# A change to a kernel

A Trainium2 kernel in raw Bass. Each change is traced through the code before it is run; then its result is given, and at the end why.

## The inputs

The reference program's inputs, by name, type and shape:

~~~text
L0_attn_hidden_states: float32 [2, 512, 512]
L0_attn_w_q: float32 [512, 4096]
L0_attn_w_k: float32 [512, 1024]
L0_attn_w_v: float32 [512, 1024]
L0_attn_w_o: float32 [4096, 512]
L0_ffn_codebook: float32 [8192, 8]
L0_ffn_idx_gate: int32 [1376, 64]
L0_ffn_idx_up: int32 [1376, 64]
L0_ffn_idx_down: int32 [512, 172]
L1_attn_qkv_w: float32 [12288, 512]
L1_attn_out_w: float32 [512, 4096]
L1_attn_gate_w: float32 [4096, 512]
L1_attn_norm_w: float32 [4096]
L1_ffn_w_gate: int32 [1376, 512]
L1_ffn_w_up: int32 [1376, 512]
L1_ffn_w_down: int32 [512, 1376]
L1_ffn_scale_gate: float32 []
L1_ffn_scale_up: float32 []
L1_ffn_scale_down: float32 []
~~~

## The kernel

This version passes the check below. Parts that the changes do not touch are left out, as marked.

~~~python
from contextlib import ExitStack
import concourse.bass as bass
from concourse import mybir
F32 = mybir.dt.float32
F32R = mybir.dt.float32r
I32 = mybir.dt.int32
BF16 = mybir.dt.bfloat16
F16 = mybir.dt.float16
AX = mybir.AxisListType
U32 = mybir.dt.uint32
ALU = mybir.AluOpType
ACT = mybir.ActivationFunctionType
P = 128
TOK = 1024
SEQ = 512
TILES = TOK // P
D = 512
KB = D // P
# ... lines 19 to 21 left out
FF = 1376
FT = (FF + P - 1) // P
# ... lines 24 to 31 left out
PIECES = [(0, [(0, q) for q in range(4)]),
# ... lines 33 to 35 left out
S_AT = [(2, 256), (2, 0), (1, 0), (0, 0)]
# ... lines 37 to 105 left out
def build(nc, x, w_q, w_k, w_v, w_o, codebook, idx, qkv_w, out_w, gate_w, norm_w, decay,
          wf_gate, wf_up, wf_down, scales, out, wdram, phases="ABCD"):
    ctx = ExitStack()
    with ctx:
        def sb(name, shape, dt=F32):
            return ctx.enter_context(nc.sbuf_tensor(name, shape, dt))
        def sem(name):
            return ctx.enter_context(nc.semaphore(name))
        acc = sb("acc", [P, TILES, D])
        x_hi = sb("x_hi", [P, KB, TOK], F32R)
        x_lo = sb("x_lo", [P, KB, TOK], F32R)
        identity = sb("identity", [P, P])
        mask = sb("mask", [P, SEQ])
        eps = sb("eps", [P, 1])
# ... lines 120 to 128 left out
        stats = sb("stats", [P, TILES, 6])
        mean_var = sb("mean_var", [P, TILES, 2])
        deviation = sb("deviation", [P, TILES])
        rstd = sb("rstd", [P, TILES])
        banks = [ctx.enter_context(nc.psum_tensor(f"bank{i}", [P, 512], F32)) for i in range(8)]
        def arenas(name, r_cols, f_cols, h_cols=0):
            stack = ExitStack()
            def cutter(arena, total):
                at = [0]
# ... lines 138 to 152 left out
            if h_cols:
                halves = [stack.enter_context(nc.sbuf_tensor(f"{t}_{name}", [P, h_cols], dt))
                          for t, dt in (("bf16", BF16), ("fp16", F16))]
                return cutter(rounded, r_cols), cutter(plain, f_cols), [cutter(h, h_cols) for h in halves], stack.close
            return cutter(rounded, r_cols), cutter(plain, f_cols), stack.close
        consts_ready = sem("consts_ready")
        may_load = sem("may_load")
# ... lines 160 to 218 stand in the diff
                    for i in range(TILES):
# ... lines 220 to 230 stand in the diff
            e.dma_start(codes_at[:, k, :].bitcast(I32), idx[bass.ts(t, 1), k, :, :].rearrange("a p c -> (a p) c")
                        ).then_inc(loaded[k], 16)
        def start_sync(e):
            if "B" in phases:
                load_idx(e, 0, 0, first_idx_loaded)
                load_idx(e, 1, 0, first_idx_loaded)
            e.dma_start(acc[:], x.rearrange("(t p) d -> p t d", p=P)).then_inc(x_loaded, 16)
        const_step = sem("const_step")
        zeroed = sem("zeroed")
        def start_vector(e):
            e.memset(identity[:], 0.0).then_inc(zeroed, 1)
            e.memset(mask[:], 0.0).then_inc(zeroed, 1)
            e.memset(eps[:], EPS).then_inc(zeroed, 1)
            e.memset(stats[:, 0, 0:1], 0.0).then_inc(zeroed, 1)
        def start_gpsimd(e):
            e.wait_ge(zeroed, 4)
            e.affine_select(out=identity[:], in_=identity[:], compare_op=ALU.not_equal, fill=1.0, base=0,
# ... lines 248 to 253 left out
                   allow_small_or_imprecise_dtypes=True).then_inc(const_step, 1)
            e.wait_ge(const_step, 4)
            e.memset(stats[:, 0, 0:1], 0.0).then_inc(consts_ready, 1)
# ... lines 257 to 263 stand in the diff
            return e.matmul(out_ap, l_lo, r_hi, start=False, stop=stop)
        if "A" in phases:
            cut_r, cut_f, close = arenas("a", 27136, 8736)
            W_SHAPE = {"k": (KB, P), "v": (KB, P), "q": (KB, GROUP * P), "o": (GROUP, D)}
# ... lines 268 to 271 left out
            v_hi, v_lo = cut_r(TILES, P), cut_r(TILES, P)
# ... lines 273 to 289 left out
            w_loaded = {k: sem(f"w{k}_loaded") for k in "kvqo"}
            w_hi_done = {k: sem(f"w{k}_hi_done") for k in "kvqo"}
            w_ready = {k: sem(f"w{k}_ready") for k in "kvqo"}
            unit_made, unit_hi, unit_out = sem("unit_made"), sem("unit_hi"), sem("unit_out")
            scores_made, masked, neg_done = sem("scores_made"), sem("masked"), sem("neg_done")
            exp_done, inv_done, probs_ready = sem("exp_done"), sem("inv_done"), sem("probs_ready")
            t_made, t_hi, t_out = sem("t_made"), sem("t_hi"), sem("t_out")
            pv_made, pv_hi, pv_out = sem("pv_made"), sem("pv_hi"), sem("pv_out")
            S_BANK, T_BANK, O_BANK, U_BANK = 0, 3, 5, 6
# ... lines 299 to 335 left out
            def a_tensor(e):
# ... lines 337 to 365 left out
                def run(g, first, last, tail=False):
                    for item, seen, base, plan, n in where(g, first, last, tail):
                        k = item[0]
                        if cnt.kind(item) == "unit":
                            u = seen["unit"]
                            if not (first and u <= 2):
                                e.wait_ge(unit_out, base["unit"] + u - 2)
# ... lines 373 to 378 left out
                            if k == "X":
                                e.wait_ge(unit_out, unit_number(plan, base, ("V", item[1])))
# ... lines 381 to 386 left out
                        elif k == "S":
                            s = item[1]
                            b = s // GROUP
                            e.wait_ge(unit_out, unit_number(plan, base, ("Q", s)))
                            if not (first and s == 0):
                                e.wait_ge(masked, (g * 8 + s) * QT)
                            for q in range(QT):
                                bank, at = S_AT[q]
# ... lines 395 to 412 left out
                        elif k == "PV":
# ... lines 414 to 417 left out
                            if piece == 0:
                                if s == 0:
                                    e.wait_ge(unit_out, unit_number(plan, base, ("X", 1)))
# ... lines 421 to 432 left out
            def a_scalar(e):
# ... lines 434 to 446 left out
                def run(g, first, last, tail=False):
                    for item, seen, base, plan, n in where(g, first, last, tail):
                        k = item[0]
                        if k in ("K", "Q", "X"):
# ... lines 451 to 453 left out
                            if k == "K":
# ... lines 455 to 457 left out
                                e.activation(k_hi[:, r], bank[:], ACT.Copy).then_inc(unit_hi, 1)
                            elif k == "Q":
# ... lines 460 to 462 left out
                                e.activation(q_hi[:, s % 2, :], bank[:], ACT.Copy, scale=SCALE).then_inc(unit_hi, 1)
                            else:
# ... lines 465 to 467 left out
                                e.activation(v_hi[:, r, :], bank[:].rearrange("p (a b) -> p a b", b=P),
                                             ACT.Copy).then_inc(unit_hi, 1)
                        elif k == "E":
# ... lines 471 to 473 left out
                            for q in range(QT):
                                c = slice(P_AT[q], P_AT[q] + (q + 1) * P)
                                e.activation(probs[:, s % 2, c], probs[:, s % 2, c], ACT.Exp,
                                             bias=neg_max[:, s % 2, q:q + 1],
                                             accum_out=row_sum[:, s % 2, q:q + 1]).then_inc(exp_done, 1)
                        elif k == "T":
                            s, piece = item[1:]
                            G = g - 1 if s == 7 else g
                            at, blocks = PIECES[piece]
# ... lines 483 to 486 left out
                            e.activation(pt_hi[:, at:at + w], banks[T_BANK + (3 * s + piece) % 2][:, 0:w],
                                         ACT.Copy).then_inc(t_hi, 1)
                        elif k == "PV" and item[2] == 2:
# ... lines 490 to 496 left out
                            e.activation(at_hi[:, b, h, :], banks[O_BANK][:], ACT.Copy).then_inc(pv_hi, 1)
# ... lines 498 to 504 left out
            def a_vector(e):
                def prep(k, g, part):
                    e.wait_ge(w_hi_done[k], g * W_PARTS[k] + part + 1)
                    e.tensor_tensor(w_part(w_lo[k], k, part), w_part(stage[k], k, part),
                                    w_part(w_hi[k], k, part).bitcast(F32), ALU.subtract).then_inc(w_ready[k], 1)
                def run(g, first, last, tail=False):
                    n_hi = 0
                    for item, seen, base, plan, n in where(g, first, last, tail):
                        k = item[0]
                        if k == "V":
                            e.wait_ge(unit_made, base["unit"] + seen["unit"])
                            e.tensor_copy(v_whole[:, item[1], :], banks[U_BANK + (seen["unit"] - 1) % 2][:]
                                          ).then_inc(unit_out, 1)
                        elif k in ("K", "Q", "X"):
# ... lines 519 to 521 left out
                            if k == "K":
                                r = slice(item[1] * SEQ, (item[1] + 1) * SEQ)
                                e.tensor_tensor(k_lo[:, r], bank[:], k_hi[:, r].bitcast(F32),
                                                ALU.subtract).then_inc(unit_out, 1)
                            elif k == "Q":
                                s = item[1]
                                e.scalar_tensor_tensor(out=q_lo[:, s % 2, :], in0=bank[:], scalar=SCALE,
                                                       in1=q_hi[:, s % 2, :].bitcast(F32), op0=ALU.mult,
                                                       op1=ALU.subtract).then_inc(unit_out, 1)
                            else:
                                r = slice(item[1] * 4, item[1] * 4 + 4)
                                e.tensor_tensor(v_lo[:, r, :], bank[:].rearrange("p (a b) -> p a b", b=P),
                                                v_hi[:, r, :].bitcast(F32), ALU.subtract).then_inc(unit_out, 1)
                        elif k == "O":
                            t = item[1] * 4 + item[2]
                            e.wait_ge(unit_made, base["unit"] + seen["unit"])
                            e.tensor_tensor(acc[:, t, :], acc[:, t, :], banks[U_BANK + (seen["unit"] - 1) % 2][:],
                                            ALU.add).then_inc(unit_out, 1)
                        elif k == "S":
# ... lines 541 to 546 left out
                            for q in range(QT):
                                bank, at = S_AT[q]
# ... lines 549 to 553 left out
                            e.tensor_scalar(neg_max[:, s % 2, :], row_max[:, s % 2, :], -1.0, None,
                                            ALU.mult).then_inc(neg_done, 1)
                        elif k == "N":
# ... lines 557 to 559 left out
                            e.reciprocal(row_inv[:, s % 2, :], row_sum[:, s % 2, :]).then_inc(inv_done, 1)
# ... lines 561 to 566 left out
                        elif k == "T":
                            s, piece = item[1:]
                            G = g - 1 if s == 7 else g
                            at, blocks = PIECES[piece]
                            w = len(blocks) * P
                            e.wait_ge(t_hi, (G * 8 + s) * 3 + piece + 1)
                            e.tensor_tensor(pt_lo[:, at:at + w], banks[T_BANK + (3 * s + piece) % 2][:, 0:w],
                                            pt_hi[:, at:at + w].bitcast(F32), ALU.subtract).then_inc(t_out, 1)
                        elif k == "PV" and item[2] == 2:
# ... lines 576 to 579 left out
                            e.tensor_tensor(at_lo[:, b, h, :], banks[O_BANK][:], at_hi[:, b, h, :].bitcast(F32),
                                            ALU.subtract).then_inc(pv_out, 1)
                        elif k == "W":
# ... lines 583 to 588 left out
                run(KV_HEADS, False, False, True)
            engines["sync"].append(a_sync)
            engines["scalar"].append(a_scalar)
# ... lines 592 to 599 stand in the diff
            N_CODES = D // CODE
            paced = sem("paced")
            IN_FLIGHT = 8
            def gather_gpsimd(e):
# ... lines 604 to 607 left out
                def body(t, first, last):
                    m = FLAST if last else P
                    for k in range(2):
# ... lines 611 to 618 left out
                        for c in range(N_CODES):
                            if c == 0:
                                e.tensor_tensor(pool_pace[:, k:k + 1], eps[0:1, :], eps[0:1, :],
                                                ALU.add).then_inc(paced, 1)
# ... lines 623 to 625 left out
                            if c == IN_FLIGHT:
# ... lines 627 to 630 left out
                                elif not first:
# ... lines 632 to 634 left out
                        write(1, t)
                body(0, True, False)
                with e.Fori(1, FT - 1) as t:
# ... lines 638 to 644 stand in the diff
                cut_r, cut_f, close = arenas(name, 10240, 5120)
            g_hi, g_lo = cut_r(2, KB, P), cut_r(2, KB, P)
            u_hi, u_lo = cut_r(2, KB, P), cut_r(2, KB, P)
            d_hi, d_lo = cut_r(2, D), cut_r(2, D)
            h_hi, h_lo = cut_r(2, TOK), cut_r(2, TOK)
            stage = [cut_f(3, D), cut_f(3, D)]
            gate = cut_f(2, SEQ)
            inner = cut_f(2, SEQ)
            if coded:
# ... lines 654 to 668 left out
                pick = {k: sem(f"pick_{k}") for k in
# ... lines 670 to 672 left out
            G_BANK, U_BANK, D_BANK, T_BANK, D_RING = 0, 2, 4, 6, 4
            s = {k: sem(f"{name}_{k}") for k in
# ... lines 675 to 686 left out
            def is_int(t, v):
                return isinstance(t, int) and t == v
            def late(n, k):
                return not isinstance(n, int) or n >= k
            def sync(e):
                def load(t, par, m):
                    rows = t * P if isinstance(t, int) else e.snap(t * P)
                    tiles2 = t * 2 if isinstance(t, int) else e.snap(t * 2)
                    now = t if isinstance(t, int) else e.snap(t)
                    whole_tiles, left, so_far = (v if isinstance(t, int) else e.snap(v) for v in
                                                 ((t + 1) * 16, (t - 1) * 3, t * per_load))
# ... lines 698 to 704 stand in the diff
                        for k in range(1 if is_int(t, FT - 1) else 2):
                            e.wait_ge(written[k], whole_tiles)
                        e.sem_inc(may_load, 1)
                    if not (isinstance(t, int) and t < 2):
                        e.wait_ge(s["w_made"] if coded else s["w_ready"], left)
# ... lines 710 to 716 stand in the diff
                        n = 1 if is_int(t, FT - 1) else 2
                        e.dma_start(stage[par][:, 0:n, :], wdram[bass.ds(tiles2, n), :, :].rearrange("k p c -> p k c")
                                    ).then_inc(done, 16)
                        if is_int(t, FT - 1):
# ... lines 721 to 723 left out
                    for k, w in enumerate((wf_gate, wf_up)):
                        e.dma_start(stage[par][:, k, :].rearrange("p (a b) -> p a b", a=KB)[:, :, 0:m].bitcast(I32),
                                    w.rearrange("(c p) n -> p c n", p=P)[:, :, bass.ds(rows, m)]).then_inc(done, 16)
                    e.dma_start(stage[par][0:m, 2, :].bitcast(I32), wf_down[bass.ds(rows, m), :]).then_inc(done, 16)
# ... lines 728 to 734 stand in the diff
            per_load = 16 if coded else 48
            def dest(k, par, lo):
                return {0: (g_hi, g_lo), 1: (u_hi, u_lo), 2: (d_hi, d_lo)}[k][lo][:, par]
# ... lines 738 to 741 left out
            def source(k, par, m):
                b = banks[T_BANK + (par + k) % 2][:] if coded else stage[par][:, k, :].bitcast(I32)
                return width(k, m, b if k == 2 else b.rearrange("p (a b) -> p a b", a=KB))
# ... lines 745 to 750 left out
            def tensor(e):
                def turn(k, t, par, m):
# ... lines 753 to 758 left out
                    if k < 2 and late(t, 2):
                        e.wait_ge(s["down_out"], (t if is_int(t, FT - 1) else t - 1) * TILES)
# ... lines 761 to 809 left out
                def up(t, par, m, half, matrices=(0, 1)):
                    r = slice(half * SEQ, (half + 1) * SEQ)
                    for k in matrices:
                        hi, lo, bank, made, out_ = ((g_hi, g_lo, G_BANK, "g_made", "silu_done"),
# ... lines 814 to 818 left out
                        if not coded and not is_int(t, 0):
                            e.wait_ge(s[out_], t * 2 + half - 1)
# ... lines 821 to 824 left out
                def down_tile(t, par, m, i):
                    if i == 0:
                        e.wait_ge(s["w_ready"], t * 3 + 3)
                    if i == 0 or (is_int(t, FT - 1) and i == TILES // 2):
                        e.wait_ge(s["h_ready"], t * 2 + (1 if is_int(t, FT - 1) and i == 0 else 2))
                    if coded and i == T_BANK - D_BANK:
                        e.wait_ge(s["w_ready"], t * 3 + (3 if isinstance(t, int) and t >= FT - 2 else 6))
                    if not (is_int(t, 0) and i < D_RING):
                        e.wait_ge(s["down_out"], t * TILES + i + 1 - D_RING)
                    r = slice(i * P, (i + 1) * P)
                    three(e, banks[D_BANK + i % D_RING][:], h_hi[0:m, par, r], h_lo[0:m, par, r], d_hi[0:m, par, :],
                          d_lo[0:m, par, :], True, True).then_inc(s["down_made"], 1)
# ... lines 837 to 839 left out
                def body(t, par, m):
                    nxt = next_of(t, par, m)
                    if coded and not nxt:
                        up(t, par, m, 0, (0,))
                        up(t, par, m, 1, (0,))
                        turn(1, t, par, m)
                        turn(2, t, par, m)
                        up(t, par, m, 0, (1,))
                        up(t, par, m, 1, (1,))
                        return
# ... lines 850 to 862 stand in the diff
            def scalar(e):
                def part(k, t, par, m):
                    if coded:
                        e.wait_ge(s["w_made"], t * 3 + k + 1)
                    elif k == 0:
                        e.wait_ge(s["loaded"], (t + 1) * per_load)
                    if not (isinstance(t, int) and t < 2):
                        if k < 2:
                            e.wait_ge(s["u_made"], (t - 1) * 2)
                        else:
                            e.wait_ge(s["down_made"], (t - 1) * TILES)
                    e.activation(width(k, m, dest(k, par, 0)), source(k, par, m), ACT.Copy,
                                 scale=1.0 if coded else scale_of(k, m)).then_inc(s["w_hi_done"], 1)
                def silu(t, par, m, half):
                    e.wait_ge(s["g_made"], t * 2 + half + 1)
                    if not is_int(t, 0):
                        e.wait_ge(s["inner_done"], t * 2 + half - 1)
                    e.activation(gate[0:m, half, :], banks[G_BANK + half][0:m, :], ACT.Silu).then_inc(s["silu_done"], 1)
                def high(t, par, m, half):
                    e.wait_ge(s["inner_done"], t * 2 + half + 1)
                    if not (isinstance(t, int) and t < 2):
                        e.wait_ge(s["down_made"], (t - 1) * TILES)
                    r = slice(half * SEQ, (half + 1) * SEQ)
                    e.activation(h_hi[0:m, par, r], inner[0:m, half, :], ACT.Copy).then_inc(s["h_hi_done"], 1)
# ... lines 887 to 893 left out
                def body(t, par, m):
# ... lines 895 to 916 left out
                    if nxt and coded:
                        spread_copies(nxt[0], range(2, ROUNDS))
                        part(0, *nxt)
                        if not is_int(nxt[0], FT - 1):
                            part(1, *nxt)
                    elif nxt:
                        part(2, *nxt)
                e.wait_ge(ready, 1)
                if not coded:
                    e.wait_ge(s["scales_loaded"], 16)
                else:
# ... lines 928 to 934 stand in the diff
                    e.scalar_tensor_tensor(out=width(k, m, dest(k, par, 1)), in0=source(k, par, m),
                                           scalar=1.0 if coded else scale_of(k, m),
                                           in1=width(k, m, dest(k, par, 0)).bitcast(F32), op0=ALU.mult,
                                           op1=ALU.subtract).then_inc(s["w_ready"], 1)
                def mult(t, par, m, half):
                    e.wait_ge(s["silu_done"], t * 2 + half + 1)
                    e.wait_ge(s["u_made"], t * 2 + half + 1)
                    if not is_int(t, 0):
                        e.wait_ge(s["h_ready"], t * 2 + half - 1)
                    e.tensor_tensor(inner[0:m, half, :], gate[0:m, half, :], banks[U_BANK + half][0:m, :],
                                    ALU.mult).then_inc(s["inner_done"], 1)
                def low(t, par, m, half):
                    r = slice(half * SEQ, (half + 1) * SEQ)
# ... lines 948 to 960 stand in the diff
                    for n in range(3):
                        flat = parts[n].rearrange("p a b -> p (a b)")
                        e.tensor_copy(flat, left).then_inc(pick["book_part"], 1)
                        e.wait_ge(pick["book_part"], 2 * n + 1)
                        if n < 2:
                            e.tensor_tensor(rest[:, n, :], left, flat, ALU.subtract).then_inc(pick["book_part"], 1)
# ... lines 967 to 983 left out
                def gather(t, par, lows=None):
# ... lines 985 to 992 left out
                    def take(q):
# ... lines 994 to 1003 left out
                        e.tensor_reduce(down_rows[:, q * w:(q + 1) * w].rearrange("p (g k) -> p g k", g=ROUND),
                                        masked_f[:, q % 2, :].rearrange("p (g l k) -> p g k l", g=ROUND, l=LO),
                                        AX.X, ALU.add).then_inc(pick["reduced"], 1)
                    for q in range(2):
                        hot(q)
                        if lows is not None:
# ... lines 1010 to 1016 stand in the diff
                        if q >= ROUNDS - 2 and not is_int(t, FT - 1):
                            part(q - (ROUNDS - 2), t, par, P)
                    if is_int(t, FT - 1):
                        add(t - 1)
                        part(0, t, par, P)
                def body(t, par, m):
                    nxt = next_of(t, par, m)
                    if nxt and coded:
# ... lines 1025 to 1047 left out
                    if not is_int(t, 0):
                        add(t - 1)
                    if nxt:
                        part(2, *nxt)
                if coded:
                    e.tensor_copy(identity_h, identity[:])
                    split_book()
                    split_codes(0)
                    gather(0, 0)
# ... lines 1057 to 1073 stand in the diff
            cut_r, cut_f, close = arenas("c", 14848, 13600)
            LIN = "kqvgo"
            c_stage = {k: cut_f(KB, P) for k in "kqvg"} | {"o": cut_f(D)}
            c_hi = {k: cut_r(KB, P) for k in "kqvg"} | {"o": cut_r(D)}
            c_lo = {k: cut_r(KB, P) for k in "kqvg"} | {"o": cut_r(D)}
            gate_f = cut_f(2, SEQ)
            whole = {k: cut_f(SEQ) for k in "kqv"}
            k_h, k_l, q_h, q_l = (cut_r(2, SEQ) for _ in range(4))
# ... lines 1082 to 1086 left out
            proj = cut_f(TILES, D)
            dec_stage, dec = cut_f(SEQ + 2), cut_f(SEQ + 2)
            rms, rms_inv, ones = cut_f(TILES), cut_f(TILES), cut_f(2)
# ... lines 1090 to 1092 left out
            c = {k: sem(f"c_{k}") for k in
# ... lines 1094 to 1097 left out
            c_loaded = {k: sem(f"c_w{k}_loaded") for k in LIN}
            c_hi_done = {k: sem(f"c_w{k}_hi_done") for k in LIN}
            c_ready = {k: sem(f"c_w{k}_ready") for k in LIN}
# ... lines 1101 to 1108 left out
            def c_sync(e):
# ... lines 1110 to 1118 left out
                }
                def load(h):
                    now = h if isinstance(h, int) else e.snap(h)
# ... lines 1122 to 1128 stand in the diff
                        e.wait_ge(c["dec_ready"], now)
                        e.sem_inc(may_load, 1)
                    e.dma_start(dec_stage[:, 0:SEQ], decay[bass.ds(now, 1), :, :].rearrange("a p n -> (a p) n")
# ... lines 1132 to 1137 left out
            def c_tensor(e):
                def chunk(j):
                    return slice(j * P, (j + 1) * P)
                def unit(k, n, b, h):
# ... lines 1142 to 1144 left out
                    if late(n * 4 + i, 2):
                        e.wait_ge(c["unit_out"], n * 4 + i - 1)
# ... lines 1147 to 1151 left out
                def turn_values(m):
                    e.wait_ge(c["unit_out"], m * 4 + 3)
# ... lines 1154 to 1167 left out
                def values(m):
# ... lines 1169 to 1173 left out
                    for j in range(CHUNKS):
                        cols = slice(PT_AT[j], PT_AT[j] + (QT - j) * P)
# ... lines 1176 to 1178 left out
                def out_tile(o, head, p, i):
                    if i == 0:
                        e.wait_ge(c["y_ready"], o + 1)
                        e.wait_ge(c_ready["o"], head + 1)
                    if late(o * 4 + i, 1):
# ... lines 1184 to 1189 stand in the diff
                        turn_values(m)
# ... lines 1191 to 1196 stand in the diff
                            scores(m, 1 - b)
                        if attend and k == "v":
                            values(m)
# ... lines 1200 to 1206 stand in the diff
                e.wait_ge(c["sq_done"], STEPS)
                for i in range(TILES):
# ... lines 1209 to 1211 left out
            def c_scalar(e):
                def prep(k, h):
# ... lines 1214 to 1219 left out
                    e.activation(c_hi[k], c_stage[k], ACT.Copy).then_inc(c_hi_done[k], 1)
                def unit(k, n, b):
# ... lines 1222 to 1230 left out
                    e.activation(dst, banks[U + i % 2][:], ACT.Sigmoid if k == "g" else ACT.Silu
                                 ).then_inc(c["unit_out"], 1)
                    if k in "kq":
                        hi = {"k": k_h, "q": q_h}[k][:, b, :]
                        e.wait_ge(c["unit_out"], n * 4 + i + 1)
                        if late(n, 2):
                            e.wait_ge(c["s_made"], (n - 1) * 3)
                        e.activation(hi, dst, ACT.Copy).then_inc(c["part_hi"], 1)
                def values_high(m):
# ... lines 1240 to 1242 left out
                    e.activation(v_h, banks[V_B][:].rearrange("p (a b) -> p a b", a=CHUNKS),
                                 ACT.Copy).then_inc(c["v_hi"], 1)
                def scores_high(m):
                    for i, (at, w, blocks) in enumerate(S_PIECES):
# ... lines 1247 to 1249 left out
                        e.activation(s_h[:, at:at + w], s_f[:, at:at + w], ACT.Copy).then_inc(c["s_hi"], 1)
# ... lines 1251 to 1255 left out
                def out_high(m, p):
# ... lines 1257 to 1259 left out
                    e.activation(y_h[:, p, :], y_f, ACT.Copy).then_inc(c["y_hi"], 1)
# ... lines 1261 to 1287 left out
                    step(h, 0, h * 2, True, not first, first, last)
                    step(h, 1, h * 2 + 1, True, True, first, last)
# ... lines 1290 to 1295 stand in the diff
                e.activation(rms, banks[U][:, 0:2 * TILES:2], ACT.Sqrt, bias=eps[:],
                             scale=1.0 / (HEADS * P)).then_inc(c["rms_sqrt"], 1)
            def c_vector(e):
                def low(k, n, b):
                    i = "kq".index(k)
                    hi = {"k": k_h, "q": q_h}[k][:, b, :]
                    lo = {"k": k_l, "q": q_l}[k][:, b, :]
                    e.wait_ge(c["part_hi"], n * 2 + i + 1)
                    e.tensor_tensor(lo, whole[k], hi.bitcast(F32), ALU.subtract).then_inc(c["part_ready"], 1)
                def values_low(m):
                    e.wait_ge(c["v_hi"], m + 1)
                    e.tensor_tensor(v_l, banks[V_B][:].rearrange("p (a b) -> p a b", a=CHUNKS), v_h.bitcast(F32),
                                    ALU.subtract).then_inc(c["v_ready"], 1)
                def scores_scaled(m):
                    for i, (at, w, blocks) in enumerate(S_PIECES):
# ... lines 1311 to 1313 left out
                        for j, col in blocks:
                            n = SEQ - j * P
                            e.tensor_tensor(s_f[:, at + col:at + col + n], banks[S_B + i][:, col:col + n],
                                            dec[:, 0:n], ALU.mult).then_inc(c["s_scaled"], 1)
                def scores_low(m):
                    for i, (at, w, blocks) in enumerate(S_PIECES):
                        e.wait_ge(c["s_hi"], m * 3 + i + 1)
                        e.tensor_tensor(s_l[:, at:at + w], s_f[:, at:at + w], s_h[:, at:at + w].bitcast(F32),
                                        ALU.subtract).then_inc(c["s_ready"], 1)
                def outputs(m, p):
                    e.wait_ge(c["squared"], m + 1)
                    e.wait_ge(c["unit_out"], m * 4 + 4)
                    e.scalar_tensor_tensor(out=y_f, in0=banks[Y_B][:], scalar=weight, in1=gate_f[:, p, :],
                                           op0=ALU.mult, op1=ALU.mult).then_inc(c["y_done"], 1)
                    e.wait_ge(c["y_hi"], m + 1)
                    e.tensor_tensor(y_l[:, p, :], y_f, y_h[:, p, :].bitcast(F32),
                                    ALU.subtract).then_inc(c["y_ready"], 1)
                def add(o, p, i):
                    e.wait_ge(c["o_made"], o * 4 + i + 1)
                    t = p * 4 + i
                    e.tensor_tensor(proj[:, t, :], proj[:, t, :], banks[O_B][:], ALU.add).then_inc(c["o_added"], 1)
                def step(h, b, n, units, attend, project):
# ... lines 1336 to 1349 left out
                    if units:
                        low("q", n, b)
                    if project:
                        add(o, b, 2)
                    if attend:
                        outputs(m, 1 - b)
                    if project:
                        add(o, b, 3)
                def body(h, first, last):
                    step(h, 0, h * 2, True, not first, not first)
# ... lines 1360 to 1365 stand in the diff
                e.wait_ge(c["rms_sqrt"], 1)
# ... lines 1367 to 1375 stand in the diff
                    e.tensor_tensor(c_lo[k], c_stage[k], c_hi[k].bitcast(F32), ALU.subtract).then_inc(c_ready[k], 1)
                def decays(h):
# ... lines 1378 to 1380 left out
                    e.tensor_tensor(dec[:, 0:SEQ + 1], dec_stage[:, 0:SEQ + 1], ones[:, 0:1].to_broadcast([P, SEQ + 1]),
                                    ALU.mult).then_inc(c["dec_ready"], 1)
                def square_sum(m, p):
                    e.wait_ge(c["squared"], m + 1)
                    e.tensor_tensor(sum_sq[:, p, :], sum_sq[:, p, :], square, ALU.add).then_inc(c["sq_done"], 1)
                def body(h, first, last):
                    if not first:
                        low("g", h)
                        square_sum(h * 2 - 1, 1)
                    decays(h)
                    if not last:
                        low("k", h + 1)
                        low("q", h + 1)
                    square_sum(h * 2, 0)
# ... lines 1395 to 1401 stand in the diff
                e.wait_ge(c["zeroed"], 1)
                for k in "kqvg":
                    low(k, 0)
                heads(e, body)
                square_sum(STEPS - 1, 1)
            engines["sync"].append(c_sync)
            engines["scalar"].append(c_scalar)
# ... lines 1409 to 1419 stand in the diff
                f(e)
        @block.gpsimd
        def _(e):
# ... lines 1423 to 1425 left out
        def _(e):
# ... lines 1427 to 1429 left out
        def _(e):
# ... lines 1431 to 1433 left out
        def _(e):
# ... lines 1435 to 1478 left out
~~~

## The check

Each version is built for the chip and then run in the instruction-level simulator with its race detector on. The run must end, and the outputs must be finite and agree with the reference within bounds. A version can fail by a data race, a semaphore race, a deadlock, NaN or inf, wrong values, a read of memory that it has not written, or a refusal by the build. The simulator fills memory that was never written with NaN and refuses most reads of bytes that still belong to an earlier tile.

## Change 1, to the kernel above

~~~diff
--- before.py
+++ after.py
@@ -160,59 +160,96 @@
         x_loaded = sem("x_loaded")
         block = ctx.enter_context(nc.Block())
         engines = {k: [] for k in ("sync", "gpsimd", "scalar", "vector", "tensor")}
-        def norm_stage(n, ready_waits, normalise, turn, store=None):
-            stat = sem(f"stat{n}")
-            dev = sem(f"dev{n}")
-            rs = sem(f"rs{n}")
-            normed = sem(f"normed{n}")
-            turned = sem(f"turned{n}")
-            hi = sem(f"x_hi_done{n}")
-            lo = sem(f"x_ready{n}")
+        def norm_stage(n, finish, finished, normalise, turn, turn_bank=0, split_turns=False, store=None):
+            HALF = TILES // 2
+            halves = [range(HALF), range(HALF, TILES)]
+            if normalise:
+                stat, aggregated, dev, rs, normed = (sem(f"{k}{n}") for k in ("stat", "aggregated", "dev", "rs", "normed"))
+            if turn:
+                turned, hi, lo = (sem(f"{k}{n}") for k in ("turned", "x_hi_done", "x_ready"))
+            def low_of(e, i):
+                e.wait_ge(hi, i + 1)
+                at = slice(i * P, (i + 1) * P)
+                e.tensor_tensor(x_lo[:, :, at], banks[turn_bank + i % 2][:].rearrange("p (a b) -> p a b", a=KB),
+                                x_hi[:, :, at].bitcast(F32), ALU.subtract).then_inc(lo, 1)
+            def lows_of_second_half(e):
+                for i in halves[1]:
+                    low_of(e, i)
             def vector(e):
-                ready_waits(e)
-                if normalise:
-                    for i in range(TILES):
-                        e.bn_stats(stats[:, i, :], acc[:, i, :]).then_inc(stat, 1)
-                    for i in range(TILES):
+                def stats_of(i):
+                    finished(e, i)
+                    e.bn_stats(stats[:, i, :], acc[:, i, :]).then_inc(stat, 1)
+                def aggregate(half):
+                    for i in halves[half]:
                         e.wait_ge(stat, i + 1)
-                        e.bn_aggr(mean_var[:, i, :], stats[:, i, :]).then_inc(stat, 1)
-                    e.wait_ge(dev, 1)
-                    e.reciprocal(rstd[:], deviation[:]).then_inc(rs, 1)
-                    e.wait_ge(rs, 1)
-                    for i in range(TILES):
+                        e.bn_aggr(mean_var[:, i, :], stats[:, i, :]).then_inc(aggregated, 1)
+                def normalised(half):
+                    at = slice(half * HALF, (half + 1) * HALF)
+                    e.wait_ge(dev, half + 1)
+                    e.reciprocal(rstd[:, at], deviation[:, at]).then_inc(rs, 1)
+                    e.wait_ge(rs, half + 1)
+                    for i in halves[half]:
                         e.tensor_scalar(acc[:, i, :], acc[:, i, :], mean_var[:, i, 0:1], rstd[:, i:i + 1],
                                         ALU.subtract, ALU.mult).then_inc(normed, 1)
-                if turn:
-                    for i in range(TILES):
-                        e.wait_ge(hi, i + 1)
-                        at = slice(i * P, (i + 1) * P)
-                        e.tensor_tensor(x_lo[:, :, at], banks[i % 2][:].rearrange("p (a b) -> p a b", a=KB),
-                                        x_hi[:, :, at].bitcast(F32), ALU.subtract).then_inc(lo, 1)
+                def low(i):
+                    if turn:
+                        low_of(e, i)
+                if normalise:
+                    for i in range(HALF + 1):
+                        finish(e, i)
+                        if i:
+                            stats_of(i - 1)
+                    aggregate(0)
+                    finish(e, HALF + 1)
+                    stats_of(HALF)
+                    normalised(0)
+                    for i in range(HALF + 2, TILES):
+                        finish(e, i)
+                        stats_of(i - 1)
+                    stats_of(TILES - 1)
+                    low(0)
+                    aggregate(1)
+                    for i in range(1, HALF):
+                        low(i)
+                    normalised(1)
+                else:
+                    for i in halves[0]:
+                        low(i)
+                if turn and not split_turns:
+                    lows_of_second_half(e)
+            def highs(e, half):
+                for i in halves[half]:
+                    e.wait_ge(turned, i + 1)
+                    at = slice(i * P, (i + 1) * P)
+                    e.activation(x_hi[:, :, at], banks[turn_bank + i % 2][:].rearrange("p (a b) -> p a b", a=KB),
+                                 ACT.Copy).then_inc(hi, 1)
             def scalar(e):
-                if normalise:
-                    e.wait_ge(stat, 2 * TILES)
-                    e.activation(deviation[:], mean_var[:, :, 1], ACT.Sqrt, bias=eps[:]).then_inc(dev, 1)
-                if turn:
-                    for i in range(TILES):
-                        e.wait_ge(turned, i + 1)
-                        at = slice(i * P, (i + 1) * P)
-                        e.activation(x_hi[:, :, at], banks[i % 2][:].rearrange("p (a b) -> p a b", a=KB),
-                                     ACT.Copy).then_inc(hi, 1)
+                for half in range(2):
+                    if normalise:
+                        at = slice(half * HALF, (half + 1) * HALF)
+                        e.wait_ge(aggregated, (half + 1) * HALF)
+                        e.activation(deviation[:, at], mean_var[:, at, 1], ACT.Sqrt, bias=eps[:]).then_inc(dev, 1)
+                    if turn and not (half and split_turns):
+                        highs(e, half)
+            def turns(e, half):
+                for i in halves[half]:
+                    if normalise:
+                        e.wait_ge(normed, i + 1)
+                    if i >= 2:
+                        e.wait_ge(lo, i - 1)
+                    for c in range(KB):
+                        t = e.transpose(banks[turn_bank + i % 2][:, c * P:(c + 1) * P], acc[:, i, c * P:(c + 1) * P],
+                                        identity[:])
+                    t.then_inc(turned, 1)
             def tensor(e):
                 if not turn:
                     return
                 if not normalise:
                     e.wait_ge(consts_ready, 1)
                     e.wait_ge(x_loaded, 16)
-                for i in range(TILES):
-                    if normalise:
-                        e.wait_ge(normed, i + 1)
-                    if i >= 2:
-                        e.wait_ge(lo, i - 1)
-                    for c in range(KB):
-                        t = e.transpose(banks[i % 2][:, c * P:(c + 1) * P], acc[:, i, c * P:(c + 1) * P],
-                                        identity[:])
-                    t.then_inc(turned, 1)
+                turns(e, 0)
+                if not split_turns:
+                    turns(e, 1)
             def sync(e):
                 if store is not None:
                     stored = sem("stored")
@@ -220,11 +257,21 @@
                         e.wait_ge(normed, i + 1)
                         e.dma_start(store[i * P:(i + 1) * P, :], acc[:, i, :]).then_inc(stored, 16)
                     e.wait_ge(stored, 16 * TILES)
+            def second_half(e, engine):
+                if split_turns:
+                    if engine == "tensor":
+                        turns(e, 1)
+                    elif engine == "scalar":
+                        highs(e, 1)
+                    else:
+                        lows_of_second_half(e)
+                if engine == "tensor":
+                    e.wait_ge(lo, TILES)
             engines["vector"].append(vector)
             engines["scalar"].append(scalar)
             engines["tensor"].append(tensor)
             engines["sync"].append(sync)
-            return lo
+            return (lo, second_half) if turn else (None, None)
         idx_loaded = [sem(f"idx_loaded{k}") for k in range(2)]
         first_idx_loaded = [sem(f"first_idx_loaded{k}") for k in range(2)]
         def load_idx(e, k, t, loaded):
@@ -257,7 +304,7 @@
         engines["sync"].append(start_sync)
         engines["gpsimd"].append(start_gpsimd)
         engines["vector"].append(start_vector)
-        x0_ready = norm_stage(0, lambda e: None, False, True)
+        x0_ready, _ = norm_stage(0, None, None, False, True)
         def three(e, out_ap, l_hi, l_lo, r_hi, r_lo, start, stop):
             e.matmul(out_ap, l_hi, r_hi, start=start, stop=False)
             e.matmul(out_ap, l_hi, r_lo, start=False, stop=False)
@@ -592,8 +639,8 @@
             engines["vector"].append(a_vector)
             engines["tensor"].append(a_tensor)
             a_units = cnt.base(KV_HEADS, "unit") + 4
-            x1_ready = norm_stage(1, lambda e: e.wait_ge(unit_out, a_units), True, "B" in phases,
-                                 out if "B" not in phases else None)
+            x1_ready, second_half1 = norm_stage(1, lambda e, i: None, lambda e, i: e.wait_ge(unit_out, a_units), True,
+                                                "B" in phases, store=out if "B" not in phases else None)
         if "B" in phases:
             gathered = [sem(f"gathered{k}") for k in range(2)]
             written = [sem(f"written{k}") for k in range(2)]
@@ -638,7 +685,7 @@
                     body(t, False, False)
                 body(FT - 1, False, True)
             engines["gpsimd"].append(gather_gpsimd)
-        def mlp(name, ready, coded):
+        def mlp(name, ready, second_half, arena_left, coded):
             if coded:
                 cut_r, cut_f, (cut_b, cut_h), close = arenas(name, 10240, 9600, 6200)
             else:
@@ -698,7 +745,7 @@
                     if coded:
                         if not is_int(t, 0):
                             e.wait_ge(pick["codes_ready"], now)
-                        e.wait_ge(ready, 1)
+                        arena_left(e)
                         e.sem_inc(may_load, 1)
                         e.dma_start(codes_d.bitcast(I32), idx[bass.ds(now, 1), 2, :, :].rearrange("a p c -> (a p) c")
                                     ).then_inc(pick["codes_loaded"], 16)
@@ -710,7 +757,7 @@
                         e.sem_inc(may_load, 1)
                     if not is_int(t, 0):
                         e.wait_ge(s["loaded"], so_far)
-                    e.wait_ge(ready, 1)
+                    arena_left(e)
                     e.sem_inc(may_load, 1)
                     done = s["loaded"]
                     if coded:
@@ -728,7 +775,7 @@
                 if not coded:
                     e.dma_start(scale_sb[:], scales.to_broadcast([P, 3])).then_inc(s["scales_loaded"], 16)
                 else:
-                    e.wait_ge(ready, 1)
+                    arena_left(e)
                     e.dma_start(book, codebook.rearrange("(b p l) k -> p b (l k)", p=P, l=LO)
                                 ).then_inc(pick["book_loaded"], 16)
                 tiles(e, load)
@@ -850,13 +897,16 @@
                     up(t, par, m, 0)
                     if coded:
                         turn(2, t, par, m)
+                    elif is_int(t, 0):
+                        second_half(e, "tensor")
                     up(t, par, m, 1)
                     if coded and nxt:
                         gather(*nxt[0:2])
                     elif not is_int(t, 0):
                         down(t - 1, 1 - par, P)
-                e.wait_ge(ready, TILES)
+                e.wait_ge(ready, TILES // 2)
                 if coded:
+                    second_half(e, "tensor")
                     gather(0, 0)
                 tiles(e, body)
                 down(FT - 1, 0, FLAST)
@@ -928,7 +978,12 @@
                     spread_copies(0, range(ROUNDS))
                 for k in range(2 if coded else 3):
                     part(k, 0, 0, P)
+                second_half(e, "scalar")
                 tiles(e, body)
+            def add_tile(e, t, i):
+                e.wait_ge(s["down_made"], t * TILES + i + 1)
+                e.tensor_tensor(acc[:, i, :], acc[:, i, :], banks[D_BANK + i % D_RING][:],
+                                ALU.add).then_inc(s["down_out"], 1)
             def vector(e):
                 def part(k, t, par, m):
                     e.wait_ge(s["w_hi_done"], t * 3 + k + 1)
@@ -948,13 +1003,9 @@
                     e.wait_ge(s["h_hi_done"], t * 2 + half + 1)
                     e.tensor_tensor(h_lo[0:m, par, r], inner[0:m, half, :], h_hi[0:m, par, r].bitcast(F32),
                                     ALU.subtract).then_inc(s["h_ready"], 1)
-                def add_tile(t, i):
-                    e.wait_ge(s["down_made"], t * TILES + i + 1)
-                    e.tensor_tensor(acc[:, i, :], acc[:, i, :], banks[D_BANK + i % D_RING][:],
-                                    ALU.add).then_inc(s["down_out"], 1)
                 def add(t):
                     for i in range(TILES):
-                        add_tile(t, i)
+                        add_tile(e, t, i)
                 def split_book():
                     left = book.rearrange("p a b -> p (a b)")
                     e.wait_ge(pick["book_loaded"], 16)
@@ -1010,7 +1061,7 @@
                             lows(q)
                     for q in range(ROUNDS):
                         if late(t, 2) and q < TILES:
-                            add_tile(t - 2, q)
+                            add_tile(e, t - 2, q)
                         take(q)
                         if q + 2 < ROUNDS:
                             hot(q + 2)
@@ -1057,17 +1108,21 @@
                 else:
                     for k in range(3):
                         part(k, 0, 0, P)
+                second_half(e, "vector")
                 tiles(e, body)
-                add(FT - 1)
             engines["sync"].append(sync)
             engines["scalar"].append(scalar)
             engines["vector"].append(vector)
             engines["tensor"].append(tensor)
-            return s["down_out"]
+            return (lambda e, i: add_tile(e, FT - 1, i),
+                    lambda e, i: e.wait_ge(s["down_out"], (FT - 1) * TILES + i + 1), s["down_made"])
         if "B" in phases:
-            coded_out = mlp("code", x1_ready, True)
-            x2_ready = norm_stage(2, lambda e: e.wait_ge(coded_out, FT * TILES), True, "C" in phases,
-                                  out if "C" not in phases else None)
+            finish, finished, code_down_made = mlp("code", x1_ready, second_half1,
+                                   lambda e: e.wait_ge(unit_out, a_units), True)
+            def arena_left(e):
+                e.wait_ge(code_down_made, FT * TILES)
+            x2_ready, second_half2 = norm_stage(2, finish, finished, True, "C" in phases, turn_bank=2, split_turns=True,
+                                                store=out if "C" not in phases else None)
         if "C" in phases:
             STEPS = 2 * HEADS
             CHUNKS = SEQ // P
@@ -1122,7 +1177,7 @@
                     for k in "kqvgo":
                         if late(h, 1):
                             e.wait_ge(c_ready[k], now)
-                        e.wait_ge(x2_ready, 1)
+                        arena_left(e)
                         e.sem_inc(may_load, 1)
                         e.dma_start(c_stage[k], src[k](now)).then_inc(c_loaded[k], 16)
                     if late(h, 1):
@@ -1184,6 +1239,8 @@
                         e.wait_ge(c["o_added"], o * 4 + i)
                     three(e, banks[O_B][:], y_h[:, p, chunk(i)], y_l[:, p, chunk(i)], c_hi["o"], c_lo["o"],
                           True, True).then_inc(c["o_made"], 1)
+                def is_first(n):
+                    return isinstance(n, int) and n == 0
                 def step(h, b, units, n, attend, project):
                     m, o = n - 1, n - 2
                     if attend:
@@ -1191,6 +1248,8 @@
                     for k, i in (("k", 0), ("q", 1), ("v", 2), ("g", 3)):
                         if units:
                             unit(k, n, b, h)
+                        if is_first(n) and k == "k":
+                            second_half2(e, "tensor")
                         if project:
                             out_tile(o, h - 1, b, i)
                         if attend and k == "k":
@@ -1200,7 +1259,7 @@
                 def body(h, first, last):
                     step(h, 0, True, h * 2, not first, not first)
                     step(h, 1, True, h * 2 + 1, True, not first)
-                e.wait_ge(x2_ready, TILES)
+                e.wait_ge(x2_ready, TILES // 2)
                 heads(e, body)
                 step(HEADS, 0, False, STEPS, True, True)
                 step(HEADS, 1, False, STEPS + 1, False, True)
@@ -1290,6 +1349,7 @@
                 e.wait_ge(x2_ready, 1)
                 for k in "kqvg":
                     prep(k, 0)
+                second_half2(e, "scalar")
                 heads(e, body)
                 step(HEADS, 0, STEPS, False, True, False, True)
                 e.wait_ge(c["rms_made"], 1)
@@ -1360,6 +1420,7 @@
                     step(h, 1, h * 2 + 1, True, True, not first)
                 e.wait_ge(x2_ready, 1)
                 e.wait_ge(c["zeroed"], 1)
+                second_half2(e, "vector")
                 heads(e, body)
                 step(HEADS, 0, STEPS, False, True, True)
                 step(HEADS, 1, STEPS + 1, False, False, True)
@@ -1367,9 +1428,9 @@
                 e.reciprocal(rms_inv, rms).then_inc(c["rms_ready"], 1)
                 e.wait_ge(c["rms_ready"], 1)
                 e.wait_ge(c["o_added"], STEPS * 4)
-                for t in range(TILES):
-                    e.scalar_tensor_tensor(out=acc[:, t, :], in0=proj[:, t, :], scalar=rms_inv[:, t:t + 1],
-                                           in1=acc[:, t, :], op0=ALU.mult, op1=ALU.add).then_inc(c["rms_used"], 1)
+            def add_projection(e, t):
+                e.scalar_tensor_tensor(out=acc[:, t, :], in0=proj[:, t, :], scalar=rms_inv[:, t:t + 1],
+                                       in1=acc[:, t, :], op0=ALU.mult, op1=ALU.add).then_inc(c["rms_used"], 1)
             def c_gpsimd(e):
                 def low(k, h):
                     e.wait_ge(c_hi_done[k], h + 1)
@@ -1395,7 +1456,7 @@
                     if not last:
                         low("v", h + 1)
                     low("o", h)
-                e.wait_ge(x2_ready, 1)
+                arena_left(e)
                 e.memset(proj, 0.0)
                 e.memset(sum_sq, 0.0)
                 e.memset(ones, 1.0).then_inc(c["zeroed"], 1)
@@ -1409,11 +1470,13 @@
             engines["vector"].append(c_vector)
             engines["tensor"].append(c_tensor)
             engines["gpsimd"].append(c_gpsimd)
-            x3_ready = norm_stage(3, lambda e: e.wait_ge(c["rms_used"], TILES), True, "D" in phases,
-                                  out if "D" not in phases else None)
+            x3_ready, second_half3 = norm_stage(3, add_projection, lambda e, i: e.wait_ge(c["rms_used"], i + 1), True,
+                                                "D" in phases, turn_bank=6, split_turns=True,
+                                                store=out if "D" not in phases else None)
         if "D" in phases:
-            whole_out = mlp("int", x3_ready, False)
-            norm_stage(4, lambda e: e.wait_ge(whole_out, FT * TILES), True, False, out)
+            finish, finished, _ = mlp("int", x3_ready, second_half3,
+                                   lambda e: e.wait_ge(c["rms_used"], TILES), False)
+            norm_stage(4, finish, finished, True, False, store=out)
         @block.sync
         def _(e):
             for f in engines["sync"]:
~~~

### Trace

1. Hunks in order.
 - norm_stage: new signature; semaphores `stat`, `aggregated`, `dev`, `rs`, `normed` only if normalising, `turned`, `hi`, `lo` only if turning; tiles in halves 0..3 and 4..7; transposes go to `banks[turn_bank + i % 2]`.
 - `second_half` added; the stage returns `(lo, second_half)` or `(None, None)`.
 - Stages 0 and 1: new arguments, bank 0, no split.
 - mlp: sync waits `arena_left`, not `ready`; tensor waits `ready` for 4; second halves placed; `add_tile` hoisted; final `add(FT - 1)` moved into the next stage's `finish`.
 - Stage 2: turn_bank 2, split. C: sync and gpsimd wait `down_made`; second half after unit k of step 0.
 - Projection add becomes `finish` of stage 3, turn_bank 6, split; int mlp waits `rms_used`; stage 4 stores.

2. Names. Stage 4 has turn False, so `hi`, `lo`, `turned` are never bound. `low(i)` tests `if turn`, scalar tests `if turn and not (...)`, tensor returns, and `return (lo, second_half) if turn else (None, None)` does not evaluate `lo`. Stage 0 leaves `stat` unbound; its vector takes the else branch and scalar skips the square root. `arena_left` inside mlp is the parameter; in C it is the function defined under "B". Semaphores made: 3 + 3·8 + 5 + 1 = 33, against 7·5 + 1 = 36 before. No growth towards the 256 on the core, of which some are reserved.

3. Coverage of the vector order with HALF = 4. The loop does finish 0..4 and stats 0..3; then aggregate(0), finish 5, stats 4, normalised(0); i = 6: finish 6, stats 5; i = 7: finish 7, stats 6; then stats 7. Every tile is finished and measured once, in order, so `stat` reaches i+1 with tile i. `aggregated` has its own count: scalar waits 4 and 8. `dev` waits 1 and 2, `rs` 1 and 2.

4. Is any same-engine read unordered, since the Trainium skill warns that the DRAIN does not make a VectorE read-after-write safe? bn_stats after the add: `finished` waits `down_out` for (FT-1)*8+i+1, or `rms_used` for i+1. bn_aggr: waits `stat`. tensor_scalar reading `mean_var`: `dev` comes from scalar after it waited `aggregated`, so bn_aggr completed. `rstd`: waits `rs`. In-place write of `acc` after bn_stats: `stat` was waited. Closed for each.

5. Can the halves deadlock in stage 2? FT = 11, so the last down is t = 10. `down_tile` i = 4 waits `down_out` ≥ 81 and i = 7 waits 84. Vector gives 81..84 in finish 0..3, each needing `down_made` 81..84, which tensor makes freely. finish 4..7 follow. normalised(0) waits `dev` 1 from scalar, which has left its body. Tensor then turns tiles 0..3: tile 2 needs `lo` 1, tile 3 `lo` 2. Vector's low(0) waits `hi` 1, from turn 0. Vector does low(0), aggregate(1), low 1..3, normalised(1). Scalar does highs 0..3, then waits `aggregated` 8, already issued before low(1). `dev` 2 then frees normalised(1). No cycle.

6. Second half in C. Tensor waits `x2_ready` 4 and issues unit k of n = 0, which needs the weights of k: sync waits `down_made` ≥ 88, loads; scalar waits `x2_ready` 1, preps k, q, v, g; gpsimd makes the lows after its memsets. None of those needs the second half. Then `turns(e, 1)`: tile 4 waits `normed` 5 and `lo` 3, tile 7 `normed` 8 and `lo` 6. Scalar is in highs(1) after its preps; vector, after `zeroed`, is in the lows. Tensor ends with `lo` ≥ 8 before any later step. With `late(n*4+i, 2)` false for unit k, no output of scalar is needed first. Closed.

7. Does unit k at n = 0 read unready columns? SEQ = 512 is four tiles, and 4 lows are waited; step b = 1 comes after `lo` 8. The column choice in `unit` is left out, but n = 0 is called with b = 0. The bank U is also left out; turn_bank 2 uses 2 and 3, and a clash with U cannot be decided from printed lines.

8. PSUM around stage 2: down uses banks 4..7 while vector adds. Banks 2 and 3 were `U_BANK` of the mlp, last read by `mult`; down of t = 10 waits `h_ready`, which vector increments after `mult`. Tensor's transposes come later still. No collision. In stage 3, banks 6 and 7 start after `normed` 1, behind `o_added` and `rms_sqrt`, so C's matmuls and readers are over.

9. Int mlp, t = 0. Tensor waits `x3_ready` 4, runs `up` half 0 into banks 0 and 2, then turns tiles 4..7 in banks 6, 7. down uses 4..7 only from t = 1, after `lo` 8. Scalar issues parts 0..2 then highs; vector issues parts 0..2 then lows; both before `silu` and `mult`. `up` half 0 needs `w_ready`, made by those parts. No cycle. At t = 0 `acc` is not written until down(0), which follows `lo` 8, so the transposes have read it.

10. Arena reuse. Code mlp: sync formerly waited `x1_ready` 1, which lay behind `unit_out` ≥ a_units; now that wait is taken directly. The printed O branch increments `unit_out` after its matmul, and the highs and lows feed those matmuls. The tail's order of items is left out. For C: could anything still read B's arena when `down_made` is 88? The last down matmuls waited `h_ready`, the final vector use of `inner` and `h_hi`; scalar's last output `h_hi` was awaited by vector. What remains, `add_tile`, reads a bank and `acc`, not the arena. So the memset of `proj` and the C loads are ordered.

11. Int arena: `proj` and `rms_inv` are still read by `add_projection`, on vector, up to `rms_used` 8, exactly what sync waits. Scalar writes after `x3_ready` 1, and low(0) stands after stats 7, hence after all eight. gpsimd's last square sum is awaited by tensor through `sq_done`, then by scalar and vector.

12. Removed `add(FT - 1)`: replaced by `finish` for tiles 0..7 in stages 2 and 4; in the int mlp the last body adds t-1 = 9, in the code mlp `gather` for t = 10 does. Stage 4's store waits `normed` i+1, so each row leaves after its normalisation.

13. x_hi and x_lo rewritten in the second half: unit k(0) may still be running, but it reads the first 512 columns while highs and lows write from 512. Earlier readers, the ups of the code mlp, precede the turns on TensorE, whose matmuls complete in program order by the Trainium skill.

14. No fault stands. The riskiest new access is the early memset and load of C's arena while the last additions still run; `e.wait_ge(code_down_made, FT * TILES)` closes it, since only banks and `acc` are read afterwards. The residue is the unseen bank U and the tail order of stage A. The forecast is a pass.

Verdict before the run: it passes the check (chance of passing: 87 in 100).

### Result

The version passed the check.

## Why change 1 passed

A near version deadlocked:

~~~text
DeadlockException: Deadlock detected!
simulate(): machine quiescent with 44 timeline(s) still parked — deadlock:
  core 0 I-16260: parked on SemWait { wait: SyncWait { sync_type: semaphore, id: 221, ant_name: Some("c_wk_ready"), wait_mode: sem_ge_imm, wait_value: Some(1), wait_reg: None }, receive_overhead_ns: 29 }
  core 0 I-1644: parked on SemWait { wait: SyncWait { sync_type: semaphore, id: 244, ant_name: Some("int_down_made"), wait_mode: sem_ge_imm, wait_value: Some(88), wait_reg: None }, receive_overhead_ns: 35 }
~~~

From that version to this one:

~~~diff
--- before.py
+++ after.py
@@ -1118,8 +1118,8 @@
                     lambda e, i: e.wait_ge(s["down_out"], (FT - 1) * TILES + i + 1), s["down_made"])
         if "B" in phases:
-            finish, finished, down_made = mlp("code", x1_ready, second_half1,
+            finish, finished, code_down_made = mlp("code", x1_ready, second_half1,
                                    lambda e: e.wait_ge(unit_out, a_units), True)
             def arena_left(e):
-                e.wait_ge(down_made, FT * TILES)
+                e.wait_ge(code_down_made, FT * TILES)
             x2_ready, second_half2 = norm_stage(2, finish, finished, True, "C" in phases, turn_bank=2, split_turns=True,
                                                 store=out if "C" not in phases else None)
@@ -1475,5 +1475,5 @@
                                                 store=out if "D" not in phases else None)
         if "D" in phases:
-            finish, finished, down_made = mlp("int", x3_ready, second_half3,
+            finish, finished, _ = mlp("int", x3_ready, second_half3,
                                    lambda e: e.wait_ge(c["rms_used"], TILES), False)
             norm_stage(4, finish, finished, True, False, store=out)
~~~

The case turns on a Python rule visible in the code: a closure looks up a free variable when it is called. `arena_left` is defined under "B", but the engine functions run later, inside the blocks (`for f in engines["sync"]:`), after all of `build` above them has executed.

In the near version the name it reads, `down_made`, is rebound under "D" by `finish, finished, down_made = mlp("int", ...)`. At emission, `arena_left` in C therefore waits on the int semaphore for `FT * TILES` = 11 * 8 = 88. The message shows exactly that: `int_down_made`, wait value 88.

The int downs come after C, since they need stage 3's transposes, which need `add_projection`. C's weight loads sit behind `arena_left(e)` in `load`, so `c_wk_ready` never reaches 1. That is the other printed wait, and the cycle closes.

Here `code_down_made` is bound once and the int result goes to `_`, so the wait names the code mlp's semaphore. `finish` and `finished` are rebound too, but they are passed as arguments to `norm_stage(2, ...)` before the rebinding, so stage 2 keeps its own pair. Inside `mlp`, `arena_left` is a parameter, bound per call. The order of the uses after that wait passed the race detector in the simulator; no chip run is shown.

The trace in hindsight. The forecast was right. The deciding point, which mlp's semaphore `arena_left` waits on when it finally runs, was only brushed: step 2 settles which `arena_left` is meant, and steps 6 and 14 rely on the code mlp's semaphore (`down_made` in step 6, `code_down_made` in step 14) without asking when that name is looked up.

In step 7, "4 lows are waited; step b = 1 comes after `lo` 8" holds, and the possible clash of banks 2 and 3 with the bank U is left open there as undecidable from the printed lines.

The counts 88, 81 to 84, `lo` 8 and 33 against 36 semaphores recount correctly. Steps 7 and 10 rest on left-out lines (bank U, column choice, stage A's tail); the pass settles those for the simulator only.

To carry over. When a deferred emitter closes over a semaphore variable, check that no later line in the same function rebinds that name before the emitter runs; a value passed as an argument is safe from this, a free variable is not.
